# A change to a kernel

A Trainium2 kernel in raw Bass. Each change is traced through the code before it is run; then its result is given, and at the end why.

## The inputs

From the reference program:

~~~python
kernel_name = 'mk_prb_d1_jaxref_r8_f93c16'
~~~

The reference program's inputs, by name, type and shape:

~~~text
L0_attn_hidden_states: float32 [32, 256, 128]
L0_attn_Wq: float32 [128, 768]
L0_attn_Wk: float32 [128, 768]
L0_attn_Wv: float32 [128, 1536]
L0_attn_Wg: float32 [128, 1536]
L0_attn_Wo: float32 [1536, 128]
L0_attn_conv_q: float32 [768, 4]
L0_attn_conv_k: float32 [768, 4]
L0_attn_conv_v: float32 [1536, 4]
L0_attn_Wgk: float32 [128, 12]
L0_attn_Wb: float32 [128, 12]
L0_attn_b_b: float32 [12]
L0_attn_A_log: float32 [12]
L0_attn_dt_bias: float32 [12]
L0_attn_g_norm_weight: float32 [128]
L0_ffn_w_gate: float32 [352, 128]
L0_ffn_w_up: float32 [352, 128]
L0_ffn_w_down: float32 [128, 352]
~~~

## The kernel

This version passes the check below. Parts that the changes do not touch are left out, as marked.

~~~python
import concourse.bass as bass
from concourse import mybir
from contextlib import ExitStack
F32 = mybir.dt.float32
BF16 = mybir.dt.bfloat16
U32 = mybir.dt.uint32
ALU = mybir.AluOpType
ACT = mybir.ActivationFunctionType
AX = mybir.AxisListType
P = 128
NH = 12
DK = 64
NP = NH // 2
TAPS = 4
I = 352
# ... lines 16 to 43 stand in the diff
def ring_plan(steps):
    uses, n, count = {}, 0, [0] * 4
    for kind, a, _ in steps:
        if kind in RING:
            for j in range(TAKES.get(kind, 1)):
# ... lines 49 to 52 left out
def build(nc, x, Wq, Wk, Wv, Wg, Wo, conv_q, conv_k, conv_v, Wgk, Wb, b_b, A_log, dt_bias, gnorm,
          w_gate, w_up, w_down, out, NB):
    T = x.shape[1]
    NT = T // P
    NU = NT * NH
# ... lines 58 to 60 left out
    dds = [a for kind, a, _ in steps if kind == "DD"]
    ring, ring_uses = ring_plan(steps)
    ctx = ExitStack()
    with ctx:
        def sb(name, shape, dt=F32):
            return ctx.enter_context(nc.sbuf_tensor(name, shape, dt))
        def sem(name):
            return ctx.enter_context(nc.semaphore(name))
        wqk = sb("wqk", [P, 2, KD])
        wv = sb("wv", [P, VD])
        ckq = sb("ckq", [P, 2, NP, TAPS])
# ... lines 72 to 78 left out
        wgu = sb("wgu", [P, 2, I])
        wd = sb("wd", [P, 3, P])
# ... lines 81 to 87 left out
        id32 = sb("id32", [P, BLK, BLK])
        mhalf = sb("mhalf", [P, 2 * NU])
        phalf = sb("phalf", [P, NU])
# ... lines 91 to 102 left out
        eb = sb("eb", [P, NT, NH])
        sp = sb("sp", [P, NT, NH])
        eb1 = sb("eb1", [P, NT, NH])
# ... lines 106 to 123 stand in the diff
        Gt = sb("Gt", [P, NT, NH, P])
        XT = sb("XT", [P, NU, P])
        Xr = sb("Xr", [P, 2, NT, P])
        laneA = sb("laneA", [96, BLK, BLK])
        laneX = sb("laneX", [96, BLK, BLK])
        laneT = sb("laneT", [96, BLK, BLK])
# ... lines 130 to 134 left out
        qse = sb("qse", [P, 4, P])
        ssO = sb("ssO", [P, NU])
        junk = sb("junk", [P, P])
        ov = sb("ov", [P, NU])
        rO = sb("rO", [P, NU])
        otb = sb("otb", [P, 2, 4, P])
        yb = sb("yb", [P, NT, P])
        NQ = NT * I
        qv = sb("qv", [P, NQ])
        qc = sb("qc", [P, NQ])
        qt = otb[:, :, :, :].rearrange("p a b c -> p (a b c)")
        qm = sb("qm", [P, NQ // QB])
        qs = sb("qs", [P, NQ // QB])
        qr = sb("qr", [P, NQ // QB])
# ... lines 149 to 155 stand in the diff
        BE = ctx.enter_context(nc.psum_tensor("bank_e", [P, 512], F32))
        BO = ctx.enter_context(nc.psum_tensor("bank_o", [P, 512], F32))
        ring_full = [sem(f"ring_full{b}") for b in range(4)]
# ... lines 159 to 168 left out
        s_kq = sem("keys_and_queries")
# ... lines 170 to 178 left out
        s_g = sem("g_ready")
        s_gm = sem("gm_ready")
        s_sq = sem("squares_ready")
# ... lines 182 to 187 stand in the diff
        s_zero = sem("diagonals_cleared")
        s_xr = sem("inverse_turned")
        s_wa = sem("w_products")
# ... lines 191 to 203 left out
        s_xqs = sem("x_quantised")
        s_hq = sem("h_quantised")
# ... lines 206 to 214 left out
        def cnt(i, per, n):
            return i * per + n
        def hold(eng):
            eng.sem_inc(s_held, 1)
        def zero(i):
            return isinstance(i, int) and i == 0
        def full(kind, a, j=0):
            return ring_full[ring[kind, a, j][0]]
        def read(kind, a, j=0):
            return ring_read[ring[kind, a, j][0]]
        def rv(i, kind, a, j=0):
            b, n = ring[kind, a, j]
            return i * ring_uses[b] + n + 1
        def bank(kind, a, j=0):
            return R[ring[kind, a, j][0]]
        def of(it):
            for kind, a, off in steps:
                if isinstance(it, int) and not 0 <= it + off < NB:
                    continue
                yield kind, a, it + off
        parity = [0]
        def run(eng, iteration):
            for it in (-1, 0):
                parity[0] = it % 2
                iteration(it)
            with eng.Fori(1, NB - 2, 2) as it:
                for n in range(2):
                    parity[0] = (1 + n) % 2
                    iteration(it + n)
            parity[0] = (NB - 1) % 2
# ... lines 245 to 250 stand in the diff
            shape[axis] = n
            return v.broadcast_to(shape)
        def krows(h):
# ... lines 254 to 257 left out
        E_SLOTS = list(range(3, NH + 6))
        O_SLOTS = list(range(5, NH + 7))
        F_SLOTS = list(range(1, NH + 2))
        x_v = x.rearrange("b (t p) d -> b p t d", p=P)
        out_v = out.rearrange("b (t p) d -> b p t d", p=P)
        to_lanes = nc.dram_tensor("to_lanes", [NBL, NU, BLK, BLK], F32, kind="Internal").ap()
        from_lanes = nc.dram_tensor("from_lanes", [NBL, NU, BLK, BLK], F32, kind="Internal").ap()
        block = ctx.enter_context(nc.Block())
        @block.sync
        def _(sp):
            with nc.allow_non_contiguous_dma(reason="weights are laid out once"):
# ... lines 269 to 283 left out
                hsf = hs[:, :, :].rearrange("p t i -> p (t i)")
                for n, w in enumerate((w_gate, w_up)):
                    dst = XT[:, 3 * n:3 * n + 3, :]
                    sp.dma_start(dst[:, 0:2, :], w[0:2 * P, :].rearrange("(c p) k -> p c k", p=P)).then_inc(s_wload, 16)
                    sp.dma_start(dst[0:I - 2 * P, 2, :], w[2 * P:I, :]).then_inc(s_wload, 16)
# ... lines 289 to 295 stand in the diff
                    if kind == "OS":
                        if not zero(i):
                            sp.wait_ge(s_yr, cnt(i, 2, 0))
# ... lines 299 to 302 left out
                    if kind == "LANES":
                        sp.wait_ge(read("GR", NH - 1), rv(i, "GR", NH - 1))
                        for q in range(NBL):
                            r = slice(BLK * q, BLK * q + BLK)
                            sp.dma_start(to_lanes[q].rearrange("u j i -> j u i"), UP[r, :, 0, r]).then_inc(s_diag, 16)
                        sp.wait_ge(s_diag, i * 16 * NBL + 16 * NBL)
                        sp.dma_start(laneA[:, :, :].rearrange("l j i -> l (j i)"),
                                     to_lanes.rearrange("q u j i -> (q u) (j i)")).then_inc(s_lin, 16)
                        sp.wait_ge(s_solved, cnt(i, 1, 1))
                        sp.dma_start(from_lanes.rearrange("q u j i -> (q u) (j i)"),
                                     laneX[:, :, :].rearrange("l j i -> l (j i)")).then_inc(s_lout, 16)
                        sp.wait_ge(s_lout, i * 16 + 16)
                        for q in range(NBL):
                            r = slice(BLK * q, BLK * q + BLK)
                            sp.dma_start(XT[r, :, r], from_lanes[q].rearrange("u j i -> j u i")).then_inc(s_xt, 16)
# ... lines 318 to 320 left out
        def _(pool):
# ... lines 322 to 327 left out
            nc.gpsimd.memset(id32[:, :, :], 0.0)
# ... lines 329 to 334 left out
            nc.gpsimd.affine_select(out=mgt[:, :], in_=ones[:, :], compare_op=ALU.is_gt, fill=0.0,
                                    base=0, pattern=[[-1, P]], channel_multiplier=1)
            nc.gpsimd.affine_select(out=negm[:, :, :], in_=negm[:, :, :], compare_op=ALU.is_gt, fill=0.0,
                                    base=0, pattern=[[0, 4], [-1, P]], channel_multiplier=1)
            nc.gpsimd.affine_select(out=id32[:, :, :], in_=id32[:, :, :], compare_op=ALU.not_equal, fill=1.0,
                                    base=0, pattern=[[1, BLK], [-1, BLK]], channel_multiplier=0)
# ... lines 341 to 343 left out
            nc.gpsimd.affine_select(out=pairsel[:, :], in_=pairsel[:, :], compare_op=ALU.is_gt, fill=0.0,
# ... lines 345 to 347 left out
            def iteration(it):
# ... lines 349 to 351 left out
                    chain[1] = chain[0]
                def link(ins):
                    chain[1] += 1
# ... lines 355 to 361 stand in the diff
                    if kind == "DD":
                        n = dds.index(a)
                        if n == 0:
                            pool.wait_ge(s_g, cnt(i, 1, 1))
                        if n >= 2:
                            pool.wait_ge(full("DD", dds[n - 2]), rv(i, "DD", dds[n - 2]))
                        elif not zero(i):
                            pool.wait_ge(full("DD", dds[n + 4]), rv(i - 1, "DD", dds[n + 4]))
                        gf = g[:, :, :].rearrange("p t h -> p (t h)")[:, 4 * a:4 * a + 4]
                        nc.gpsimd.tensor_tensor(out=gm[:, n % 2, :, :], in0=bc(gf, 2, P),
                                                in1=bc(mle[:, :], 1, 4), op=ALU.mult).then_inc(s_gm, 1)
                    if kind == "CJ":
                        pool.wait_ge(read("SS", NP - 1), rv(i, "SS", NP - 1))
                        nc.gpsimd.tensor_tensor(out=sqk[:, :], in0=sse[:, 0, :, :].rearrange("p t h -> p (t h)"),
                                                in1=phalf[:, :], op=ALU.pow).then_inc(s_sqk, 1)
                    if kind == "LANES":
# ... lines 378 to 397 stand in the diff
                            link(nc.gpsimd.memset(UP[r, :, 0, r], 0.0))
                        pool.sem_inc(s_zero, 1)
                    if kind == "OS":
                        pool.wait_ge(s_ov, cnt(i, 1, 1))
                        nc.gpsimd.tensor_tensor(out=rO[:, :], in0=ov[:, :], in1=mhalf[:, 0:NU],
# ... lines 403 to 411 left out
        def _(act):
# ... lines 413 to 415 left out
            def iteration(it):
# ... lines 417 to 419 left out
                    chain[1] = chain[0]
                def link(ins):
                    chain[1] += 1
# ... lines 423 to 434 stand in the diff
                        nc.scalar.activation(lz[:, :, :], ez[:, :, :], ACT.Ln, bias=1.0).then_inc(s_ez, 1)
                    if kind == "GC":
                        nc.scalar.activation(eGR[:, :, :].rearrange("p a u -> p (a u)"), b[:, 0:2 * NU],
                                             ACT.Exp).then_inc(read("GC", 0), 1)
                    if kind == "DD":
                        nc.scalar.activation(UP[:, 4 * a:4 * a + 4, 1, :], b[:, :], ACT.Exp)\
                          .then_inc(read("DD", a), 1)
                    if kind == "QK":
                        KQ = kq(1)
                        for w in range(2):
# ... lines 445 to 451 stand in the diff
                        act.wait_ge(s_kq, cnt(i, NP, a + 1))
                        nc.scalar.activation(sq[:, a % 2, :, :], KQ[:, a, :, :], ACT.Square).then_inc(s_sq, 1)
                    if kind == "VP":
                        for n in range(2):
                            h = 2 * a + n
# ... lines 457 to 463 stand in the diff
                        t, q = a % 2, a // 2
                        nc.scalar.activation(Gt[:, t, 4 * q:4 * q + 4, :], b[:, :], ACT.Silu).then_inc(read(kind, a), 1)
                    if kind == "XQ":
                        nc.scalar.activation(xqT[:, :], b[:, 0:T], ACT.Copy).then_inc(read("XQ", 0), 1)
                    if kind == "FU":
                        nc.scalar.activation(hs[:, a, :], b[:, 0:I], ACT.Silu).then_inc(read("FU", a, 0), 1)
# ... lines 470 to 476 stand in the diff
                        if h is not None:
                            act.wait_ge(s_wa, cnt(i, NH, h + 1))
                            nc.scalar.activation(Wm[:, h % 2, :, :, :].rearrange("p t w n -> p (t w n)"), BW[:, :],
                                                 ACT.Copy).then_inc(s_wr, 1)
                        if a in E_SLOTS:
                            act.wait_ge(s_be, cnt(i, len(E_SLOTS), E_SLOTS.index(a) + 1))
                            h = stage(a, 3)
                            if h is not None:
                                ins = nc.scalar.activation(eps0[:, h % 6, :], BE[:, 0:P], ACT.Copy)
                            h = stage(a, 4)
                            if h is not None:
                                ins = nc.scalar.activation(Sb[krows(h), h % 2, :], BE[krows(h), P:2 * P], ACT.Copy)
                            h = stage(a, 6)
                            if h is not None:
                                ins = nc.scalar.activation(eps1[:, h % 2, :], BE[:, 2 * P:3 * P], ACT.Copy)
                            ins.then_inc(s_er, 1)
                        h = stage(a, 8)
                        if h is not None:
                            out_squares(i, h, link)
# ... lines 496 to 502 stand in the diff
                act.wait_ge(s_or, cnt(i, len(O_SLOTS), O_SLOTS.index(h + 7) + 1))
                for t in range(NT):
                    u = t * NH + h
                    link(nc.scalar.activation(junk[:, :], V[:, t, h, :], ACT.Square,
                                              accum_out=ssO[:, u:u + 1]))
                act.sem_inc(s_osum, 1)
# ... lines 509 to 516 left out
        def _(dve):
            total = [0]
            def setup_link(ins):
# ... lines 520 to 553 stand in the diff
            nc.vector.tensor_copy(wgu[:, 0, :], BW[:, 0:I])
            nc.vector.tensor_copy(wgu[:, 1, :], BF[:, 0:I])
            nc.vector.tensor_copy(wd[:, 0:2, :], BE[:, 0:2 * P])
            nc.vector.tensor_copy(wd[0:I - 2 * P, 2, :], BE[0:I - 2 * P, 2 * P:3 * P])
            setup_link(nc.vector.memset(XT[:, 0:6, :], 0.0))
            dve.sem_inc(s_setd, 1)
            chain = [0, total[0], 0]
            def iteration(it):
# ... lines 562 to 565 left out
                def link(ins):
                    chain[1] += 1
                    ins.then_inc(s_dch, 1)
                    dve.wait_ge(s_dch, i0 * base + chain[1])
                def taps(acc, src, wt, last):
                    for s in range(1, TAPS):
                        for n in range(2):
                            ins = nc.vector.scalar_tensor_tensor(
                                acc[:, n, s:T], src[:, n * T:n * T + T - s], wt(n)[:, TAPS - 1 - s:TAPS - s],
                                acc[:, n, s:T], ALU.mult, ALU.add)
                        if s < TAPS - 1:
# ... lines 577 to 590 stand in the diff
                                                          ALU.subtract, ALU.mult)
# ... lines 592 to 598 stand in the diff
                        dve.sem_inc(read("ZB", 0), 1)
# ... lines 600 to 605 stand in the diff
                        link(nc.vector.tensor_tensor(g[:, :, :], sp[:, :, :], bc(negA[:, :], 1, NT), ALU.mult))
                        dve.sem_inc(s_g, 1)
                        link(nc.vector.tensor_scalar(eb1[:, :, :], eb[:, :, :], 1.0, None, ALU.add))
                        link(nc.vector.reciprocal(beta[:, :, :], eb1[:, :, :]))
                    if kind == "CJ":
                        dve.wait_ge(read("SS", NP - 1), rv(i, "SS", NP - 1))
                        sk = sse[:, 0, :, :].rearrange("p t h -> p (t h)")
# ... lines 613 to 636 stand in the diff
                        for t in range(NT):
                            ins = nc.vector.tensor_tensor(V[:, t, 2 * a:2 * a + 2, :],
# ... lines 639 to 676 stand in the diff
                        if a in F_SLOTS:
                            dve.wait_ge(s_fb, cnt(i, len(F_SLOTS), F_SLOTS.index(a) + 1))
                            h = stage(a, 1)
                            if h is not None:
                                nc.vector.tensor_copy(W2[DK:P, h % 2, :, :], BF[DK:P, 2 * P:3 * P]
                                                      .rearrange("p (t n) -> p t n", t=NT))
                                ins = nc.vector.tensor_tensor(
                                    UP[:, h::NH, 0, :], XT[:, h::NH, :],
                                    BF[:, 0:2 * P].rearrange("p (t n) -> p t n", t=NT), ALU.subtract)
                            h = stage(a, 2)
                            if h is not None:
                                tu = UP[0:DK, h::NH, 0, DK:P]
                                ins = nc.vector.tensor_tensor(tu, tu, BF[0:DK, 3 * P:4 * P]
                                                              .rearrange("p (t n) -> p t n", t=NT), ALU.add)
                            ins.then_inc(s_fr, 1)
                        if a in O_SLOTS:
                            dve.wait_ge(s_bo, cnt(i, len(O_SLOTS), O_SLOTS.index(a) + 1))
                            h = stage(a, 5)
# ... lines 695 to 703 stand in the diff
                                nc.vector.tensor_copy(V[:, 0, h, :], BO[:, 2 * P:3 * P])
                                link(nc.vector.tensor_tensor(V[:, 1, h, :], BO[:, 3 * P:4 * P], qse[:, h % 4, :],
                                                             ALU.add))
# ... lines 707 to 713 stand in the diff
                        for c in range(6):
                            t, q = c // 3, c % 3
                            dve.wait_ge(read("GP", t + 2 * q), rv(i, "GP", t + 2 * q))
                            for h in range(4 * q, 4 * q + 4):
                                u = t * NH + h
                                v = V[:, t, h, :]
                                ins = nc.vector.scalar_tensor_tensor(v, v, rO[:, u:u + 1], Gt[:, t, h, :],
                                                                     ALU.mult, ALU.mult)
                            ins.then_inc(s_og, 1)
                    if kind == "WO" and a % 3 == 2:
# ... lines 724 to 729 left out
                        ins = nc.vector.tensor_tensor(yb[:, t, :], (BW, BF)[t][:, 0:P], xres[:, t, :], ALU.add)
                        ins.then_inc(s_yr, 1)
                        if t == 1:
                            dve.wait_ge(s_yr, cnt(i, 2, 2))
                            dve.sem_inc(s_yb, 1)
            def turn(i, h):
                if h >= 2:
                    dve.wait_ge(s_wa, cnt(i, NH, h - 1))
                for t in range(NT):
                    ins = nc.vector.transpose(Xr[:, h % 2, t, :], XT[:, t * NH + h, :])
                ins.then_inc(s_xr, 1)
# ... lines 741 to 748 left out
        def _(pe):
            mm = nc.tensor.matmul
            pe.wait_ge(s_setp, 4)
            pe.wait_ge(s_setd, 1)
            for n, b in enumerate((BW, BF)):
                for c in range(3):
                    m = min(P, I - c * P)
                    ins = nc.tensor.transpose(b[:, c * P:c * P + m], XT[0:m, 3 * n + c, :], ident[0:m, 0:m])
            dn = hs[:, :, :].rearrange("p t i -> p (t i)")
            for c in range(3):
                m = min(P, I - c * P)
                ins = nc.tensor.transpose(BE[0:m, c * P:c * P + P], dn[:, c * P:c * P + m], ident[:, :])
            ins.then_inc(s_sett, 1)
            pe.wait_ge(s_setd, 2)
            def iteration(it):
                def take(kind, a, j=0):
                    b, n = ring[kind, a, j]
# ... lines 766 to 768 left out
                for kind, a, i in of(it):
                    if kind == "XN":
                        b = take("XN", 0)
# ... lines 772 to 774 left out
                        ins.then_inc(full("XN", 0), 1)
                    if kind == "ZB":
                        b = take("ZB", 0)
                        pe.wait_ge(read("XN", 0), rv(i, "XN", 0))
# ... lines 779 to 781 left out
                        ins.then_inc(full("ZB", 0), 1)
                    if kind == "GC":
# ... lines 784 to 787 left out
                        mm(b[:, NU:2 * NU], mgt[:, :], gf, start=True, stop=True).then_inc(full("GC", 0), 1)
                    if kind == "DD":
# ... lines 790 to 793 left out
                        mm(b[:, :], identb[:, :], negm[:, :, :].rearrange("p u n -> p (u n)"), start=False, stop=True)\
                            .then_inc(full("DD", a), 1)
                    if kind == "QK":
# ... lines 797 to 800 left out
                        ins.then_inc(full("QK", a), 1)
                    if kind == "SS":
                        b = take("SS", a)
                        pe.wait_ge(s_sq, cnt(i, NP, a + 1))
# ... lines 805 to 809 left out
                        ins.then_inc(full("SS", a), 1)
                    if kind == "GR":
# ... lines 812 to 817 left out
                        ins.then_inc(full("GR", a), 1)
                    if kind == "KT":
# ... lines 820 to 822 left out
                        ins.then_inc(full("KT", a), 1)
                    if kind == "VP":
# ... lines 825 to 829 left out
                        ins.then_inc(full("VP", a), 1)
                    if kind == "VT":
# ... lines 832 to 837 left out
                        ins.then_inc(full("VT", a), 1)
                    if kind == "GP":
# ... lines 840 to 842 left out
                        mm(b[:, :], xnT[:, o:o + P], wg[:, q * 512:(q + 1) * 512], start=True, stop=True)\
                            .then_inc(full("GP", a), 1)
                    if kind == "XQ":
                        b = take("XQ", 0)
                        pe.wait_ge(s_xqs, cnt(i, 1, 1))
                        for t in range(NT):
                            ins = nc.tensor.transpose(b[:, t * P:t * P + P], xq[:, t, :], ident[:, :])
                        ins.then_inc(full("XQ", 0), 1)
                    if kind == "FU":
                        pe.wait_ge(read("XQ", 0), rv(i, "XQ", 0))
                        for j in range(2):
                            b = take("FU", a, j)
                            mm(b[:, 0:I], xqT[:, a * P:(a + 1) * P], wgu[:, j, :], start=True, stop=True)\
                                .then_inc(full("FU", a, j), 1)
                    if kind == "HT":
                        b = take("HT", a)
                        pe.wait_ge(s_hq, cnt(i, 1, 1))
# ... lines 860 to 862 left out
                        ins.then_inc(full("HT", a), 1)
                    if kind == "SLOT":
# ... lines 865 to 879 left out
                        if a in F_SLOTS:
# ... lines 881 to 892 left out
                            if h is not None:
                                hold(pe)
                                for t in range(NT):
                                    u = t * NH + h
                                    ins = mm(BF[0:DK, 3 * P + t * DK:3 * P + (t + 1) * DK], W2[DK:P, h % 2, t, :],
                                             UP[DK:P, u, 0, DK:P], start=True, stop=True)
                            ins.then_inc(s_fb, 1)
                        if a in E_SLOTS:
# ... lines 901 to 904 left out
                            if h is not None:
                                if h == 0:
                                    pe.wait_ge(read("VT", 5), rv(i, "VT", 5))
                                pe.wait_ge(s_fr, cnt(i, len(F_SLOTS), F_SLOTS.index(h + 2) + 1))
                                ins = mm(BE[:, 0:P], UP[:, h, 0, :], V[:, 0, h, :], start=True, stop=True)
                            h = stage(a, 4)
                            if h is not None:
                                if h == 0:
                                    pe.wait_ge(read("KT", 0), rv(i, "KT", 0))
                                    pe.wait_ge(read("KT", 1), rv(i, "KT", 1))
                                ins = mm(BE[krows(h), P:2 * P], Kt[:, h, :], eps0[:, h % 6, :], start=True, stop=True)
                            h = stage(a, 6)
                            if h is not None:
                                pe.wait_ge(s_r1, cnt(i, NH, h + 1))
                                ins = mm(BE[:, 2 * P:3 * P], UP[:, NH + h, 0, :], V[:, 1, h, :], start=True, stop=True)
                            ins.then_inc(s_be, 1)
                        if a in O_SLOTS:
# ... lines 922 to 926 left out
                            if h is not None:
                                for w in range(2):
                                    ins = mm(BO[:, w * P:(w + 1) * P], KQ[krows(h), h // 2, w, P:2 * P], Sb[krows(h), h % 2, :],
                                             start=True, stop=True)
                            h = stage(a, 7)
                            if h is not None:
                                if a not in E_SLOTS:
                                    pe.wait_ge(s_er, cnt(i, len(E_SLOTS), len(E_SLOTS)))
                                for t in range(NT):
                                    e = eps0[:, h % 6, :] if t == 0 else eps1[:, h % 2, :]
                                    ins = mm(BO[:, (2 + t) * P:(3 + t) * P], UP[:, t * NH + h, 1, :], e,
                                             start=True, stop=True)
                            ins.then_inc(s_bo, 1)
                    if kind == "OT":
                        b = (BE, BO)[a % 2]
# ... lines 942 to 950 left out
                    if kind == "WO":
                        t, q = a // 3, a % 3
                        y = (BW, BF)[t]
                        if q == 0:
                            if t == 0:
                                pe.wait_ge(read("HT", 0), rv(i, "HT", 0))
# ... lines 957 to 963 stand in the diff
                            ins = mm(y[:, 0:P], otb[:, a % 2, n, :], wo[:, h, :], start=False, stop=(h == NH - 1))
                        if q == 2:
                            ins.then_inc(s_y, 1)
# ... lines 967 to 987 left out
~~~

## The check

Each version is built for the chip and then run in the instruction-level simulator with its race detector on. The run must end, and the outputs must be finite and agree with the reference within bounds. A version can fail by a data race, a semaphore race, a deadlock, NaN or inf, wrong values, a read of memory that it has not written, or a refusal by the build. The simulator fills memory that was never written with NaN and refuses most reads of bytes that still belong to an earlier tile.

## Change 1, to the kernel above

~~~diff
--- before.py
+++ after.py
@@ -16,28 +16,49 @@
 QB = 16
 BLK = 32
 NBL = P // BLK
-BETWEEN = {0: [("XN", 0)], 2: [("ZB", 0)], 4: [("GC", 0)], 5: [("QK", 0)], 6: [("SS", 0)],
-           7: [("QK", 1)], 8: [("SS", 1)], 9: [("QK", 2)], 10: [("SS", 2)], 11: [("QK", 3)],
-           12: [("SS", 3)], 13: [("QK", 4)], 14: [("SS", 4)], 15: [("QK", 5)], 16: [("SS", 5), ("DD", 0)],
-           17: [("DD", 3), ("DD", 1)], 18: [("DD", 4), ("DD", 2), ("DD", 5)]}
+BETWEEN = {k: [] for k in range(NH + 7)}
+def place(slot, *kinds):
+    BETWEEN[slot] += list(kinds)
+place(0, ("LN2", 0))
+place(1, ("XN", 0), ("XNr", 0), ("XQ0", 0))
+place(2, ("ZB", 0), ("ZBr", 0), ("XQ0", 1))
+place(3, ("ZBe", 0), ("ZBg", 0), ("XQ", 0), ("XQr", 0))
+place(4, ("GC", 0), ("GCr", 0))
+for _p in range(NP):
+    place(3 + _p, ("QK", _p), ("QKr", _p))
+    place(4 + _p, ("QKt", _p))
+    place(5 + _p, ("QKs", _p))
+    place(6 + _p, ("SS", _p))
+    place(7 + _p, ("SSr", _p))
+place(10, ("FU", 0), ("FUr", 0))
+place(11, ("FUm", 0), ("FU", 1), ("FUr", 1))
+place(12, ("FUm", 1), ("CJ", 0), ("DD", 0), ("DD", 3), ("DDr", 0), ("DDr", 3))
+for _n in range(5):
+    place(12 + _n, ("HQ", _n))
+place(13, ("GR", 0), ("GRr", 0))
+place(14, ("GR", 1), ("GR", 2), ("GRr", 1), ("GRr", 2))
+place(15, ("GR", 3), ("GRr", 3), ("DD", 1), ("DD", 4), ("DDr", 1), ("DDr", 4))
+place(16, ("GR", 4), ("GR", 5), ("GRr", 4), ("GRr", 5))
+place(17, ("GR", 6), ("GR", 7), ("GRr", 6), ("GRr", 7))
+place(18, ("DD", 2), ("DD", 5), ("DDr", 2), ("DDr", 5))
 def steps_of_an_iteration():
-    s = []
+    s = [("LN", 0, 1)]
     for k in range(NH + 7):
-        s += [("SLOT", k, 0)] + [(kind, a, 1) for kind, a in BETWEEN.get(k, [])]
-    s += [("OS", 0, 0), ("CJ", 0, 1)]
-    s += [("GR", h, 1) for h in range(NH)]
-    s += [("LANES", 0, 1), ("OG", 0, 0)]
-    s += [("KT", 0, 1), ("KT", 1, 1), ("VP", 0, 1)]
+        s += [("SLOT", k, 0)] + [(kind, a, 1) for kind, a in BETWEEN[k]]
+    for h in range(8, NH):
+        s += [("GR", h, 1), ("GRr", h, 1)]
+    s += [("LANES", 0, 1), ("OS", 0, 0), ("HT", 0, 1), ("HTr", 0, 1), ("HT", 1, 1), ("HTr", 1, 1)]
+    s += [("KT", 0, 1), ("KTr", 0, 1), ("KT", 1, 1), ("KTr", 1, 1)]
+    s += [("VP", 0, 1), ("VPr", 0, 1), ("OG", 0, 0), ("VPt", 0, 1), ("SOLVE", 0, 1), ("VPs", 0, 1)]
     for c in range(6):
-        s += [("OT", c, 0)]
+        s += [("OT", c, 0), ("OTr", c, 0)]
         if c:
             s += [("WO", c - 1, 0)]
     s += [("WO", 5, 0)]
     for c in range(1, 6):
-        s += [("VP", c, 1), ("VT", c - 1, 1)]
-    s += [("GP", 0, 1), ("VT", 5, 1), ("XQ", 0, 1), ("GP", 1, 1), ("FU", 0, 1), ("FU", 1, 1)]
-    s += [("GP", c, 1) for c in range(2, 6)]
-    s += [("HQ", 0, 1), ("HT", 0, 1), ("HT", 1, 1)]
+        s += [("VP", c, 1), ("VPr", c, 1), ("VT", c - 1, 1), ("GP", c - 1, 1), ("VPt", c, 1), ("VPs", c, 1),
+              ("GPr", c - 1, 1), ("VTr", c - 1, 1)]
+    s += [("GP", 5, 1), ("VT", 5, 1), ("GPr", 5, 1), ("VTr", 5, 1), ("TURN", 0, 1)]
     return s
 RING = ("XN", "ZB", "GC", "DD", "QK", "SS", "GR", "KT", "VP", "VT", "GP", "XQ", "FU", "HT")
 TAKES = {"FU": 2}
@@ -106,18 +127,18 @@
         beta = sb("beta", [P, NT, NH])
         g = sb("g", [P, NT, NH])
         eGR = sb("eGR", [P, 2, NU])
-        negG = sb("negG", [P, NU])
+        negG2 = sb("negG2", [P, 2, NU])
         sse = sb("sse", [P, 2, NT, NH])
         rinv = sb("rinv", [P, NU])
         cj = sb("cj", [P, NU])
         sqk = sb("sqk", [P, NU])
-        bq = sb("bq", [P, NU])
+        bq2 = sb("bq2", [P, 2, NU])
         kr = sb("kr", [P, NH])
         gm = sb("gm", [P, 2, 4, P])
         KQ2 = sb("KQ2", [P, 2, NP, 2, T])
         sq = sb("sq", [P, 2, 2, T])
         vc = sb("vc", [P, 2, 2, T])
-        eG = sb("eG", [P, NU])
+        eG2 = sb("eG2", [P, 2, NU])
         UP = sb("UP", [P, NU, 2, P])
         Kt = sb("Kt", [P, NH, DK])
         V = sb("V", [P, NT, NH, P])
@@ -149,7 +170,7 @@
         xq = sb("xq", [P, NT, P])
         xqT = sb("xqT", [P, T])
         hs = sb("hs", [P, NT, I])
-        hT = sb("hT", [P, 3, NT, P])
+        hT2 = sb("hT2", [P, 2, 3, NT, P])
         R = [ctx.enter_context(nc.psum_tensor(f"ring{b}", [P, 512], F32)) for b in range(4)]
         BW = ctx.enter_context(nc.psum_tensor("bank_w", [P, 512], F32))
         BF = ctx.enter_context(nc.psum_tensor("bank_f", [P, 512], F32))
@@ -182,6 +203,7 @@
         s_sqk = sem("key_norms")
         s_diag = sem("diagonals_written")
         s_lin = sem("lanes_loaded")
+        s_init = sem("lanes_set")
         s_lout = sem("lanes_written")
         s_solved = sem("lanes_solved")
         s_xt = sem("inverses_stored")
@@ -245,6 +267,8 @@
             iteration(NB - 1)
         def kq(off):
             return KQ2[:, (parity[0] + off) % 2, :, :, :]
+        def par(off):
+            return (parity[0] + off) % 2
         def bc(ap, axis, n):
             v = ap.unsqueeze(axis)
             shape = list(v.shape)
@@ -289,7 +313,7 @@
                 sp.dma_start(hsf[:, 0:I], w_down).then_inc(s_wload, 16)
             def iteration(it):
                 for kind, a, i in of(it):
-                    if kind == "XN":
+                    if kind == "LN":
                         if not zero(i):
                             sp.wait_ge(s_xused, i)
                         sp.dma_start(xin[:, :, :], x_v[i]).then_inc(s_x, 16)
@@ -355,7 +379,7 @@
                     ins.then_inc(s_pch, 1)
                     pool.wait_ge(s_pch, i0 * base + chain[1])
                 for kind, a, i in of(it):
-                    if kind == "XN":
+                    if kind == "LN":
                         pool.wait_ge(s_var, cnt(i, 1, 1))
                         nc.gpsimd.tensor_tensor(out=rstd[:, :], in0=veps[:, :], in1=mhalf[:, 0:NT],
                                                 op=ALU.pow).then_inc(s_rstd, 1)
@@ -378,20 +402,8 @@
                         if not zero(i):
                             pool.wait_ge(s_lout, i * 16)
                             hold(pool)
-                        link(nc.gpsimd.tensor_copy(laneX[:, :, :], id32[0:96, :, :]))
-                        pool.wait_ge(s_lin, i * 16 + 16)
-                        for j in range(BLK - 1):
-                            n = BLK - 1 - j
-                            t = laneT[:, 0:j + 1, 0:n]
-                            link(nc.gpsimd.tensor_tensor(out=t, in0=laneX[:, 0:j + 1, j:j + 1].broadcast_to([96, j + 1, n]),
-                                                         in1=laneA[:, j:j + 1, j + 1:BLK].broadcast_to([96, j + 1, n]),
-                                                         op=ALU.mult))
-                            w = laneX[:, 0:j + 1, j + 1:BLK]
-                            ins = nc.gpsimd.tensor_tensor(out=w, in0=w, in1=t, op=ALU.subtract)
-                            if j < BLK - 2:
-                                link(ins)
-                            else:
-                                ins.then_inc(s_solved, 1)
+                        nc.gpsimd.tensor_copy(laneX[:, :, :], id32[0:96, :, :]).then_inc(s_init, 1)
+                        pool.wait_ge(s_diag, i * 16 * NBL + 16 * NBL)
                         for q in range(NBL):
                             r = slice(BLK * q, BLK * q + BLK)
                             hold(pool)
@@ -423,12 +435,16 @@
                     ins.then_inc(s_ach, 1)
                     act.wait_ge(s_ach, i0 * base + chain[1])
                 for kind, a, i in of(it):
-                    b = bank(kind, a) if kind in RING else None
-                    if kind in RING and kind not in ("ZB", "SS", "GR", "KT", "VT"):
+                    b = None
+                    if kind[:2] in RING and kind in ("XNr", "GCr", "DDr", "QKr", "VPr", "GPr", "XQr", "FUr", "HTr"):
+                        kind = kind[:2]
+                        b = bank(kind, a)
                         act.wait_ge(full(kind, a), rv(i, kind, a))
+                    elif kind in RING:
+                        continue
                     if kind == "XN":
                         nc.scalar.activation(xnT[:, :], b[:, 0:T], ACT.Copy).then_inc(read("XN", 0), 1)
-                    if kind == "ZB":
+                    if kind == "ZBe":
                         act.wait_ge(s_z, cnt(i, 1, 1))
                         nc.scalar.activation(eb[:, :, :], z[:, :, NH:], ACT.Exp, scale=-1.0)
                         link(nc.scalar.activation(ez[:, :, :], nabs[:, :, :], ACT.Exp))
@@ -445,7 +461,7 @@
                             ins = nc.scalar.activation(KQ[:, a, w, :], b[:, w * T:(w + 1) * T], ACT.Copy,
                                                        scale=ckq[:, w, a, TAPS - 1:TAPS])
                         ins.then_inc(s_tap, 1)
-                    if kind == "SS":
+                    if kind == "QKs":
                         KQ = kq(1)
                         act.wait_ge(read("QK", a), rv(i, "QK", a))
                         nc.scalar.activation(KQ[:, a, :, :], KQ[:, a, :, :], ACT.Silu).then_inc(s_kq, 1)
@@ -457,7 +473,7 @@
                             ins = nc.scalar.activation(vc[:, a % 2, n, :], b[:, n * T:(n + 1) * T], ACT.Copy,
                                                        scale=cvv[:, h, TAPS - 1:TAPS])
                         ins.then_inc(s_vtap, 1)
-                    if kind == "VT":
+                    if kind == "VPs":
                         act.wait_ge(read("VP", a), rv(i, "VP", a))
                         nc.scalar.activation(vc[:, a % 2, :, :], vc[:, a % 2, :, :], ACT.Silu).then_inc(s_vs, 1)
                     if kind == "GP":
@@ -470,7 +486,7 @@
                     if kind == "HT":
                         for c in range(3):
                             m = min(P, I - c * P)
-                            ins = nc.scalar.activation(hT[0:m, c, a, :], b[0:m, c * P:c * P + P], ACT.Copy)
+                            ins = nc.scalar.activation(hT2[0:m, par(1), c, a, :], b[0:m, c * P:c * P + P], ACT.Copy)
                         ins.then_inc(read("HT", a), 1)
                     if kind == "SLOT":
                         h = stage(a, 0)
@@ -496,7 +512,7 @@
                     if kind == "OS":
                         for h in range(NH + 7 - 8, NH):
                             out_squares(i, h, link)
-                    if kind == "OT":
+                    if kind == "OTr":
                         act.wait_ge(s_otf, cnt(i, 6, a + 1))
                         nc.scalar.activation(otb[:, a % 2, :, :], (BE, BO)[a % 2][:, :], ACT.Copy).then_inc(s_otr, 1)
             def out_squares(i, h, link):
@@ -520,34 +536,43 @@
                 total[0] += 1
                 ins.then_inc(s_dch, 1)
                 dve.wait_ge(s_dch, total[0])
-            def quantise(dst, src, n, link):
+            def quantise(part, dst, src, n, link):
                 nb = n // QB
                 v, c, tt = qv[:, 0:n], qc[:, 0:n], qt[:, 0:n]
                 by = lambda ap: ap.rearrange("p (b e) -> p b e", e=QB)
-                link(nc.vector.tensor_reduce(qm[:, 0:nb], by(src), AX.X, ALU.max, apply_absolute_value=True))
-                link(nc.vector.tensor_scalar(qs[:, 0:nb], qm[:, 0:nb], 1.0 / 6.0, 1e-12, ALU.mult, ALU.max))
-                link(nc.vector.reciprocal(qr[:, 0:nb], qs[:, 0:nb]))
-                link(nc.vector.tensor_tensor(by(v), by(src), bc(qr[:, 0:nb], 2, QB), ALU.mult))
-                link(nc.vector.tensor_scalar(v.bitcast(U32), v.bitcast(U32), 0x7FFFFFFF, None, ALU.bitwise_and))
-                link(nc.vector.tensor_scalar(c, v, 5.0, 2.0, ALU.is_gt, ALU.mult))
-                link(nc.vector.scalar_tensor_tensor(c, v, 3.5, c, ALU.is_gt, ALU.add))
-                link(nc.vector.scalar_tensor_tensor(c, v, 2.5, c, ALU.is_gt, ALU.add))
-                link(nc.vector.tensor_scalar(tt, v, 1.75, None, ALU.is_gt))
-                link(nc.vector.scalar_tensor_tensor(c, c, 2.0, tt, ALU.mult, ALU.add))
-                for m in (1.25, 0.75, 0.25):
-                    link(nc.vector.scalar_tensor_tensor(c, v, m, c, ALU.is_gt, ALU.add))
-                link(nc.vector.scalar_tensor_tensor(v.bitcast(U32), src.bitcast(U32), 0x80000000, c.bitcast(U32),
-                                                    ALU.bitwise_and, ALU.bitwise_or))
-                link(nc.vector.tensor_scalar(qm[:, 0:nb], qs[:, 0:nb], 0.5, None, ALU.mult))
-                return nc.vector.tensor_tensor(by(dst), by(v), bc(qm[:, 0:nb], 2, QB), ALU.mult)
+                if part == 0:
+                    link(nc.vector.tensor_reduce(qm[:, 0:nb], by(src), AX.X, ALU.max, apply_absolute_value=True))
+                    link(nc.vector.tensor_scalar(qs[:, 0:nb], qm[:, 0:nb], 1.0 / 6.0, 1e-12, ALU.mult, ALU.max))
+                    link(nc.vector.reciprocal(qr[:, 0:nb], qs[:, 0:nb]))
+                    link(nc.vector.tensor_tensor(by(v), by(src), bc(qr[:, 0:nb], 2, QB), ALU.mult))
+                if part == 1:
+                    link(nc.vector.tensor_scalar(v.bitcast(U32), v.bitcast(U32), 0x7FFFFFFF, None, ALU.bitwise_and))
+                    link(nc.vector.tensor_scalar(c, v, 5.0, 2.0, ALU.is_gt, ALU.mult))
+                    link(nc.vector.scalar_tensor_tensor(c, v, 3.5, c, ALU.is_gt, ALU.add))
+                if part == 2:
+                    link(nc.vector.scalar_tensor_tensor(c, v, 2.5, c, ALU.is_gt, ALU.add))
+                    link(nc.vector.tensor_scalar(tt, v, 1.75, None, ALU.is_gt))
+                    link(nc.vector.scalar_tensor_tensor(c, c, 2.0, tt, ALU.mult, ALU.add))
+                if part == 3:
+                    for m in (1.25, 0.75, 0.25):
+                        link(nc.vector.scalar_tensor_tensor(c, v, m, c, ALU.is_gt, ALU.add))
+                if part == 4:
+                    link(nc.vector.scalar_tensor_tensor(v.bitcast(U32), src.bitcast(U32), 0x80000000, c.bitcast(U32),
+                                                        ALU.bitwise_and, ALU.bitwise_or))
+                    link(nc.vector.tensor_scalar(qm[:, 0:nb], qs[:, 0:nb], 0.5, None, ALU.mult))
+                    return nc.vector.tensor_tensor(by(dst), by(v), bc(qm[:, 0:nb], 2, QB), ALU.mult)
             dve.wait_ge(s_wload, 16 * 19)
             dve.wait_ge(s_setp, 4)
             nc.vector.tensor_scalar(wo[:, :, :], wo[:, :, :], gw[:, 0:1], None, ALU.mult)
             for n in range(2):
                 src = XT[:, 3 * n:3 * n + 3, :].rearrange("p c k -> p (c k)")
-                setup_link(quantise(src, src, 3 * P, setup_link))
+                for part in range(5):
+                    ins = quantise(part, src, src, 3 * P, setup_link)
+                setup_link(ins)
             dn = hs[:, :, :].rearrange("p t i -> p (t i)")[:, 0:I]
-            setup_link(quantise(dn, dn, I, setup_link))
+            for part in range(5):
+                ins = quantise(part, dn, dn, I, setup_link)
+            setup_link(ins)
             dve.wait_ge(s_seta, 1)
             nc.vector.tensor_scalar(negA[:, :], negA[:, :], -1.0, None, ALU.mult).then_inc(s_setd, 1)
             dve.wait_ge(s_sett, 1)
@@ -577,14 +602,15 @@
                             link(ins)
                     ins.then_inc(last, 1)
                 for kind, a, i in of(it):
-                    b = bank(kind, a) if kind in RING else None
-                    if kind == "XN":
+                    b = bank(kind[:2], a) if (kind[:2], a, 0) in ring else None
+                    if kind == "LN":
                         dve.wait_ge(s_x, i * 16 + 16)
                         for t in range(NT):
                             link(nc.vector.bn_stats(stats[:, t, :], xin[:, t, :]))
                             hold(dve)
                             link(nc.vector.bn_aggr(mv[:, t, :], stats[:, t, :]))
                         nc.vector.tensor_scalar(veps[:, :], mv[:, :, 1], 1e-5, None, ALU.add).then_inc(s_var, 1)
+                    if kind == "LN2":
                         dve.wait_ge(s_rstd, cnt(i, 1, 1))
                         for t in range(NT):
                             ins = nc.vector.tensor_scalar(xn[:, t, :], xin[:, t, :], mv[:, t, 0:1], rstd[:, t:t + 1],
@@ -592,7 +618,7 @@
                         link(ins)
                         dve.sem_inc(s_xn, 1)
                         dve.sem_inc(s_xused, 1)
-                    if kind == "ZB":
+                    if kind == "ZBr":
                         dve.wait_ge(full("ZB", 0), rv(i, "ZB", 0))
                         link(nc.vector.tensor_tensor(z[:, :, :], b[:, 0:4 * NH].rearrange("p (t n) -> p t n", t=NT),
                                                      bc(zbias[:, :], 1, NT), ALU.add))
@@ -600,6 +626,7 @@
                         link(nc.vector.tensor_scalar(nabs[:, :, :].bitcast(U32), z[:, :, 0:NH].bitcast(U32), 0x80000000, None,
                                                      ALU.bitwise_or))
                         dve.sem_inc(s_z, 1)
+                    if kind == "ZBg":
                         dve.wait_ge(s_ez, cnt(i, 1, 1))
                         link(nc.vector.scalar_tensor_tensor(sp[:, :, :], z[:, :, 0:NH], 0.0, lz[:, :, :],
                                                             ALU.max, ALU.add))
@@ -613,24 +640,24 @@
                         link(nc.vector.reciprocal(rinv[:, :], sk))
                         link(nc.vector.tensor_tensor(cj[:, :], rinv[:, :], beta[:, :, :].rearrange("p t h -> p (t h)"),
                                                      ALU.mult))
-                        link(nc.vector.tensor_scalar(bq[:, :], sse[:, 1, :, :].rearrange("p t h -> p (t h)"),
+                        link(nc.vector.tensor_scalar(bq2[:, par(1), :], sse[:, 1, :, :].rearrange("p t h -> p (t h)"),
                                                      1e-5 * DK, None, ALU.mult))
                         dve.wait_ge(read("GC", 0), rv(i, "GC", 0))
-                        link(nc.vector.tensor_copy(eG[:, :], eGR[:, 0, :]))
-                        link(nc.vector.tensor_scalar(negG[:, :], eGR[:, 0, :], -1.0, None, ALU.mult))
+                        link(nc.vector.tensor_copy(eG2[:, par(1), :], eGR[:, 0, :]))
+                        link(nc.vector.tensor_scalar(negG2[:, par(1), :], eGR[:, 0, :], -1.0, None, ALU.mult))
                         link(nc.vector.tensor_tensor(kr[:, :], cj[:, 0:NH], eGR[:, 1, 0:NH], ALU.mult))
-                    if kind == "QK":
+                    if kind == "QKt":
                         dve.wait_ge(s_tap, cnt(i, NP, a + 1))
                         taps(kq(1)[:, a, :, :], b, lambda n: ckq[:, n, a, :], read("QK", a))
-                    if kind == "SS":
+                    if kind == "SSr":
                         dve.wait_ge(full("SS", a), rv(i, "SS", a))
                         nc.vector.tensor_scalar(sse[:, :, :, 2 * a:2 * a + 2],
                                                 b[:, 0:8].rearrange("p (w t n) -> p w t n", w=2, t=NT),
                                                 1e-6, None, ALU.add).then_inc(read("SS", a), 1)
-                    if kind == "VP":
+                    if kind == "VPt":
                         dve.wait_ge(s_vtap, cnt(i, 6, a + 1))
                         taps(vc[:, a % 2, :, :], b, lambda n: cvv[:, 2 * a + n, :], read("VP", a))
-                    if kind == "VT":
+                    if kind == "VTr":
                         if a == 0:
                             dve.wait_ge(s_sqk, cnt(i, 1, 1))
                         dve.wait_ge(full("VT", a), rv(i, "VT", a))
@@ -639,38 +666,59 @@
                                                           b[:, t * 2 * P:(t + 1) * 2 * P].rearrange("p (h n) -> p h n", h=2),
                                                           bc(sqk[:, t * NH + 2 * a:t * NH + 2 * a + 2], 2, P), ALU.mult)
                         ins.then_inc(read("VT", a), 1)
-                    if kind == "GR":
+                    if kind == "GRr":
                         dve.wait_ge(full("GR", a), rv(i, "GR", a))
-                        if a == 0:
-                            dve.wait_ge(read("DD", dds[-1]), rv(i, "DD", dds[-1]))
+                        if a % 4 == 0:
+                            dve.wait_ge(read("DD", a // 4), rv(i, "DD", a // 4))
+                            dve.wait_ge(read("DD", 3 + a // 4), rv(i, "DD", 3 + a // 4))
                         for t in range(NT):
                             u = t * NH + a
                             ins = nc.vector.scalar_tensor_tensor(
                                 UP[:, u, :, :], b[:, t * 2 * P:(t + 1) * 2 * P].rearrange("p (k n) -> p k n", k=2),
                                 cj[:, u:u + 1], bc(UP[:, u, 1, :], 1, 2), ALU.mult, ALU.mult)
                         ins.then_inc(read("GR", a), 1)
-                    if kind == "KT":
+                    if kind == "KTr":
                         dve.wait_ge(full("KT", a), rv(i, "KT", a))
                         h0 = NP * a
                         nc.vector.tensor_tensor(Kt[:, h0:h0 + NP, :],
                                                 b[:, 0:NP * DK].rearrange("p (h d) -> p h d", d=DK),
                                                 bc(kr[:, h0:h0 + NP], 2, DK), ALU.mult).then_inc(read("KT", a), 1)
-                    if kind == "XQ":
+                    if kind == "XQ0":
                         xnf = xn[:, :, :].rearrange("p t d -> p (t d)")
-                        link(quantise(xq[:, :, :].rearrange("p t d -> p (t d)"), xnf, NT * P, link))
-                        dve.sem_inc(s_xqs, 1)
-                    if kind == "FU":
+                        for part in ((0, 1, 2), (3, 4))[a]:
+                            ins = quantise(part, xq[:, :, :].rearrange("p t d -> p (t d)"), xnf, NT * P, link)
+                        if a == 1:
+                            ins.then_inc(s_xqs, 1)
+                    if kind == "HQ":
+                        hf = hs[:, :, :].rearrange("p t i -> p (t i)")
+                        if a == 0:
+                            dve.wait_ge(read("FU", 1, 1), rv(i, "FU", 1, 1))
+                        ins = quantise(a, hf, hf, NQ, link)
+                        if a == 4:
+                            ins.then_inc(s_hq, 1)
+                    if kind == "SOLVE":
+                        dve.wait_ge(s_init, cnt(i, 1, 1))
+                        dve.wait_ge(s_lin, i * 16 + 16)
+                        for j in range(BLK - 1):
+                            n = BLK - 1 - j
+                            t = laneT[:, 0:j + 1, 0:n]
+                            link(nc.vector.tensor_tensor(t, laneX[:, 0:j + 1, j:j + 1].broadcast_to([96, j + 1, n]),
+                                                         laneA[:, j:j + 1, j + 1:BLK].broadcast_to([96, j + 1, n]),
+                                                         ALU.mult))
+                            w = laneX[:, 0:j + 1, j + 1:BLK]
+                            ins = nc.vector.tensor_tensor(w, w, t, ALU.subtract)
+                            if j < BLK - 2:
+                                link(ins)
+                            else:
+                                ins.then_inc(s_solved, 1)
+                    if kind == "TURN":
+                        dve.wait_ge(s_xt, i * 16 * NBL + 16 * NBL)
+                        turn(i, 0)
+                    if kind == "FUm":
                         dve.wait_ge(read("FU", a, 0), rv(i, "FU", a, 0))
                         dve.wait_ge(full("FU", a, 1), rv(i, "FU", a, 1))
                         nc.vector.tensor_tensor(hs[:, a, :], hs[:, a, :], bank("FU", a, 1)[:, 0:I], ALU.mult)\
                           .then_inc(read("FU", a, 1), 1)
-                    if kind == "HQ":
-                        hf = hs[:, :, :].rearrange("p t i -> p (t i)")
-                        dve.wait_ge(read("FU", 1, 1), rv(i, "FU", 1, 1))
-                        link(quantise(hf, hf, NQ, link))
-                        dve.sem_inc(s_hq, 1)
-                        dve.wait_ge(s_xt, i * 16 * NBL + 16 * NBL)
-                        turn(i, 0)
                     if kind == "SLOT":
                         if 1 <= a + 1 < NH:
                             turn(i, a + 1)
@@ -695,9 +743,9 @@
                             if h is not None:
                                 u = NH + h
                                 v1 = V[:, 1, h, :]
-                                nc.vector.scalar_tensor_tensor(v1, BO[:, 0:P], negG[:, u:u + 1], v1, ALU.mult, ALU.add)\
+                                nc.vector.scalar_tensor_tensor(v1, BO[:, 0:P], negG2[:, par(0), u:u + 1], v1, ALU.mult, ALU.add)\
                                   .then_inc(s_r1, 1)
-                                link(nc.vector.tensor_scalar(qse[:, h % 4, :], BO[:, P:2 * P], eG[:, u:u + 1], None,
+                                link(nc.vector.tensor_scalar(qse[:, h % 4, :], BO[:, P:2 * P], eG2[:, par(0), u:u + 1], None,
                                                              ALU.mult))
                             h = stage(a, 7)
                             if h is not None:
@@ -707,7 +755,7 @@
                             dve.sem_inc(s_or, 1)
                     if kind == "OS":
                         dve.wait_ge(s_osum, cnt(i, NH, NH))
-                        link(nc.vector.scalar_tensor_tensor(ov[:, :], ssO[:, :], 1.0 / P, bq[:, :], ALU.mult, ALU.add))
+                        link(nc.vector.scalar_tensor_tensor(ov[:, :], ssO[:, :], 1.0 / P, bq2[:, par(0), :], ALU.mult, ALU.add))
                         dve.sem_inc(s_ov, 1)
                     if kind == "OG":
                         dve.wait_ge(s_ro, cnt(i, 1, 1))
@@ -957,7 +1005,7 @@
                                 pe.wait_ge(read("HT", 1), rv(i, "HT", 1))
                             for c in range(3):
                                 m = min(P, I - c * P)
-                                mm(y[:, 0:P], hT[0:m, c, t, :], wd[0:m, c, :], start=(c == 0), stop=False)
+                                mm(y[:, 0:P], hT2[0:m, par(0), c, t, :], wd[0:m, c, :], start=(c == 0), stop=False)
                         pe.wait_ge(s_otr, cnt(i, 6, a + 1))
                         for n in range(4):
                             h = 4 * q + n
~~~

### Trace

1. Hunks in order.
   - The schedule is rebuilt. LN opens an iteration, and the XN, ZB, GC, QK, SS, FU, HQ and DD pieces and GR 0 to 7 are spread over slots 0 to 18. SOLVE and TURN are new kinds.
   - negG, bq, eG and hT become parity pairs; s_init and par() are added.
   - SP and Pool rename XN to LN. Pool LANES keeps only the laneX copy and the diagonal memsets.
   - ACT selects its ring work by "r" kinds. SS becomes QKs, VT becomes VPs, ZB becomes ZBe and OT becomes OTr.
   - DVE splits quantise into five parts, renames its readers and takes over the lane solve.
   - PE reads hT2.

2. Ring names. ACT maps "QKr" to "QK" and skips bare ring kinds with `continue`. "ZBe", "QKs", "VPs" and "OTr" miss both branches and keep b=None, and none of them uses b. On DVE, `(kind[:2], a, 0) in ring` gives the right bank for "ZBr", "SSr", "QKt", "GRr" and "VTr". FUm names its bank itself.

3. Can the four-bank ring lock up? Takes in slots 10 to 12 are SS4, FU0 (two), SS5, FU1 (two), DD0, DD3.
   - FU1's first take needs SS4 read, and SSr 4 precedes it in slot 11.
   - FU1's second take needs FU0's first bank, read by FUr 0 in slot 10.
   - DD0 needs FU0's second bank, read by FUm 0 in slot 11. DD3 needs SS5, read by SSr 5 early in slot 12.
   No reader stands behind the taker it feeds.

4. Lane solve. Pool waits `s_lout, i * 16`, copies id32 and increments s_init. DVE waits s_init at i+1 and `s_lin, i * 16 + 16`. Every solve step is linked except the last, which increments s_solved. SP waits s_solved before reading laneX. Pool clears UP diagonals after `s_diag` reaches 64(i+1), so the reads have landed. SP sits in LANES until SOLVE. Before SOLVE, DVE passes OS, HT, KTr, VPr and OG; their printed waits name PE, ACT and Pool. No cycle shows.

5. Early writes to UP. DDr 0 and 3 in slot 12 write heads 0 to 3, column 1. In slot 12 the last reader, `stage(a, 7)`, is at head 5. DDr 1 and 4 in slot 15 write heads 4 to 7 while stage 7 is at head 8. DD 2 in slot 18 is issued on PE after head 11's matmul. ACT waits for full DD, and TensorE matmuls complete in program order, so the reads are over. GR 7 in slot 17 likewise trails head 10.

6. Values crossing iterations. CJ(i+1) runs in slot 12 while slots still need eG and negG of i; `par(1)` writes and `par(0)` reads take opposite halves. bq2 and hT2 do the same. With kr and cj, the readers are GRr and KTr of the same i. Space grows by 72 fp32 for the small arrays and 768 fp32 for hT2, 3360 bytes per partition. The total cannot be formed from the printed lines.

7. quantise. Parts 0 to 4 run in order on DVE, linked. XQ0 (slots 1 and 2) finishes with qv, qc and qm before HQ (slots 12 to 16). The scratch qt is otb, whose last PE reads precede s_y, and s_y precedes DVE's result of WO. OTr writes otb after HT, which needs s_hq. Closed.

8. sq has two halves, chosen by `a % 2`. ACT writes `sq[:, a % 2, :, :]` in QKs, and PE's SS a consumes it after `s_sq, cnt(i, NP, a + 1)`. What keeps square a behind PE's SS a-2? The printed ACT waits are `read("QK", a)` and its own s_kq; neither names SS. The old order had QK a after SS a-1 on PE, and ACT waited full QK a, which closed it.

9. The new order inside slot 5+a is SSr a-2, SS a-1, QKs a, QKt a+1, QK a+2, QKr a+2. Before QKs a, ACT has passed QKr a+1 in slot 4+a. PE issued QK a+1 after SS a-2 of that slot. For a=2: QKr 3 in slot 6 follows SS 0 in slot 6. For a=4: QKr 5 in slot 8 follows SS 2. Closed for a up to 4.

10. For a=5 there is no QK 6. QKs 5 stands in slot 10 and SS 3 in slot 9. ACT's last full wait is QK 5 in slot 8, before SS 3. FUr 0 is placed in slot 10 after QKs 5, so it comes too late. In a steady iteration, SLOT 10 makes ACT wait `s_wa, cnt(i, NH, h + 1)` with h=10. PE raises that after slot 9, so SS 3 is finished.

11. The first trip is it=-1. `of` drops offset-0 steps because `0 <= it + off` fails, so no SLOT is run and that wait is absent. The remaining path is `read("QK", 5)`, raised by DVE's QKt 5 in slot 9. DVE has by then waited full SS 2 (SSr 2, same slot) and s_tap 6, but not SS 3; SSr 3 is in slot 10. Nothing leads from SS 3 on PE to ACT's square 5. SS 3 reads sq half 1 and square 5 overwrites sq half 1.

12. Could SS 3 be ordered by an unseen line? The matmul lines 805 to 809 are left out, but they are on PE; a wait there cannot hold ACT. The ACT block around QKs is printed whole. In time, SS 3 is likely to run well before square 5, since ACT still has square 4 to do. Values would then be right, but the semaphore order is missing.

13. The vc halves, the similar case: VPr a waits full VP a, which PE issues after VT a-2. It holds in the prologue too. gm keeps its full DD waits with dds = 0,3,1,4,2,5.

14. Ranking: the only open place is sq half 1 in the prologue, between PE's SS 3 and ACT's Square 5. No schedule adds an ordering edge, so a detector that follows semaphores should report it on the first trip. Deadlock and wrong values have no support in the printed lines. The forecast is a data race, with doubt over whether the detector needs actual overlap.

Verdict before the run: it fails with a data race (chance of passing: 32 in 100).

### Result

The version failed with a data race.

~~~text
RaceCondition: Single-core race (core 0)
WRITE(sq) without proper synchronization with prior op READ(sq) which is PE instruction #42, but this WRITE is only synchronized with PE instructions through #41.
Prior Instruction I-5645 :  PE Matmult wait:S[squares_ready]>=4 out=[dt.float32@ring1_set:[[512, 128], [1, 2]]] in=[dt.float32@pairsel_set:[[2, 128], [1, 2]], dt.float32@sq_set+512:[[1024, 128], [1, 128]]] start_tensor_calc=True stop_tensor_calc=True tile_size=(128, 128) tile_position=(0, 0) 
Current Instruction I-491 : ACT Activation wait:S[keys_and_queries]>=6 out=[dt.float32@sq_set+512:[[1024, 128], [1, 512]]] in=[dt.float32@KQ2_set+2560:[[6144, 128], [1, 512]], 0, 1, 0] func=ActivationFunctionType.Square  update:S[squares_ready]++1
~~~

## Trying a fix

Steps 10 and 11 found this: PE #42, waiting squares_ready>=4, is SS 3 reading sq half 1, and the ACT Square waiting keys_and_queries>=6 is square 5. A repair must order square a after SS a-2; the bank's full count in QKs does so on every trip.

~~~diff
--- before.py
+++ after.py
@@ -467,4 +467,6 @@
                         nc.scalar.activation(KQ[:, a, :, :], KQ[:, a, :, :], ACT.Silu).then_inc(s_kq, 1)
                         act.wait_ge(s_kq, cnt(i, NP, a + 1))
+                        if a >= 2:
+                            act.wait_ge(full("SS", a - 2), rv(i, "SS", a - 2))
                         nc.scalar.activation(sq[:, a % 2, :, :], KQ[:, a, :, :], ACT.Square).then_inc(s_sq, 1)
                     if kind == "VP":
~~~

ACT now holds square a until PE has completed SS a-2, which needs only square a-2 and stands one slot earlier, so no cycle arises. Squares 0 and 1 stay behind the previous SS 4 and SS 5 through ACT's full waits on FU. Later increments of the same bank come from PE in order, so the count is safe. No space is added. What remains is a second fault hidden behind the first in the large reordering. Chance of passing: 82 in 100.

The patched version passed the check.

The run confirms that the added wait closes the reported pair and that no second fault shows; the patched version was not run on a chip. It is a cure: it gives up only the overlap of square a with SS a-2, already excluded for a=2 to 4. The forecast's "needs only square a-2" is false: SS also takes its bank first, with `b = take("SS", a)`. Lines 766 to 768 of `take` and lines 805 to 809 of SS are left out, so that no cycle arises rests on the pass and not on the printed lines alone.

## Why change 1 failed

A half of `sq` may be overwritten only after PE's last read of it, and that needs a path of semaphores from the read to the write, on every trip. In the kernel before the change, QK 5 followed SS 4 on PE, and ACT's `full(kind, a)` wait for QK 5 covered SS 3. The Trainium skill's architecture overview says that engines run in parallel and synchronise only through semaphores, so a chip has the same hazard.

The trace in hindsight. The forecast was right, and steps 8 to 11 reached the reported pair; step 11 decided it. The result settles step 14's doubt: the detector reports a missing order. Step 12's "likely to run well before square 5" is a guess about timing that no run shows. Step 6 left the space total unformed; the patched version, with the same buffers, passed, so it fits. Step 7's claim about `otb` leans partly on left-out WO lines. Its "linked" is false for the last instruction of part 4 in XQ0 and HQ, which only raises `s_xqs` or `s_hq`. Step 4's list of what DVE passes before SOLVE leaves out VPt, which waits `s_vtap` from ACT; HT and VPr have no branch on DVE.

To carry over. When a schedule change moves the steps that write and read a two-half buffer, find for every index what orders each overwrite after its last reader, including the last index, where the next ring take is missing, and the prologue, where slot waits are absent.
